# Expert stage: tiles for the up weights, tracking of scattered results, and order of the final sums

A Trainium2 kernel in raw Bass, reviewed for correctness before it was run.

## The reference

~~~python
import numpy as np
import jax
import jax.numpy as jnp
def _softmax(x, axis=-1):
    return jax.nn.softmax(x, axis=axis)
def _gelu(x):
    return jax.nn.gelu(x, approximate=True)
def _silu(x):
    return jax.nn.silu(x)
def _sigmoid(x):
    return jax.nn.sigmoid(x)
def _layernorm(x, axis=-1, eps=1e-05):
    m = jnp.mean(x, axis=axis, keepdims=True)
    v = jnp.var(x, axis=axis, keepdims=True)
    return (x - m) / jnp.sqrt(v + eps)
def _scatter_add(tgt, idx, src, axis=0):
    return tgt.at[idx].add(src)
def _segment_sum(src, seg, n):
    return jax.ops.segment_sum(src, seg, n)
kernel_name = 'mk_lm_tower_d1_tok_ids768_r4_78cf5c'
def setup_inputs(seed: int=0):
    np.random.seed(seed)
    _w = jnp.asarray
    def _rec_inputs():
        import jax
        import jax.numpy as jnp
        _rk = jax.random.key(seed)
        x = jax.random.randint(jax.random.fold_in(_rk, 1), (8, 512), 0, 8000, jnp.int32)
        return x
    x = _rec_inputs()
    def _L0_tok_setup():
        import jax, jax.numpy as jnp
        import numpy as np
        N_QUBITS = 6
        N_LAYERS = 3
        DIM = 1 << N_QUBITS
        VOCAB = 8000
        EMBED = 192
        B, S = (16, 1024)
        def _cnot_perm(control, target):
            idx = np.arange(DIM)
            cbit = idx >> N_QUBITS - 1 - control & 1
            flipped = idx ^ 1 << N_QUBITS - 1 - target
            return np.where(cbit == 1, flipped, idx)
        _idx = np.arange(DIM)
        Z_SIGNS = np.stack([1.0 - 2.0 * (_idx >> N_QUBITS - 1 - q & 1) for q in range(N_QUBITS)], axis=1).astype(np.float32)
        def _apply_ry(state, theta, q):
            T = state.shape[0]
            left, right = (1 << q, 1 << N_QUBITS - 1 - q)
            s = state.reshape(T, left, 2, right)
            c = jnp.cos(theta * 0.5)[:, None, None]
            sn = jnp.sin(theta * 0.5)[:, None, None]
            a0, a1 = (s[:, :, 0, :], s[:, :, 1, :])
            out = jnp.stack([c * a0 - sn * a1, sn * a0 + c * a1], axis=2)
            return out.reshape(T, DIM)
        def _apply_rz(state, theta, q):
            T = state.shape[0]
            left, right = (1 << q, 1 << N_QUBITS - 1 - q)
            s = state.reshape(T, left, 2, right)
            ph = jnp.exp(1j * (theta * 0.5)).astype(state.dtype)[:, None, None]
            out = jnp.stack([jnp.conj(ph) * s[:, :, 0, :], ph * s[:, :, 1, :]], axis=2)
            return out.reshape(T, DIM)
        def _circuit_expvals(params):
            T = params.shape[0]
            state = jnp.zeros((T, DIM), dtype=jnp.complex64).at[:, 0].set(1.0)
            for layer in range(N_LAYERS):
                for q in range(N_QUBITS):
                    state = _apply_ry(state, params[:, layer, q, 0], q)
                    state = _apply_rz(state, params[:, layer, q, 1], q)
                if layer < N_LAYERS - 1:
                    for q in range(N_QUBITS - 1):
                        state = state[:, _cnot_perm(q, q + 1)]
                    if N_QUBITS > 2:
                        state = state[:, _cnot_perm(N_QUBITS - 1, 0)]
            probs = state.real ** 2 + state.imag ** 2
            return probs @ jnp.asarray(Z_SIGNS)
        key = jax.random.key(seed)
        k1, k2, k3, k4 = jax.random.split(key, 4)
        token_ids = jax.random.randint(k1, (B, S), 0, VOCAB)
        quantum_params = jax.random.normal(k2, (VOCAB, N_LAYERS, N_QUBITS, 2), dtype=jnp.float32) * 0.1
        post_w = jax.random.normal(k3, (EMBED, N_QUBITS), dtype=jnp.float32) / np.sqrt(N_QUBITS)
        post_b = jax.random.normal(k4, (EMBED,), dtype=jnp.float32) * 0.01
        return {'token_ids': token_ids, 'quantum_params': quantum_params, 'post_w': post_w, 'post_b': post_b}
    _L0_tok_all = _L0_tok_setup()
    _L0_tok_in = {k: v for k, v in _L0_tok_all.items() if k in ('quantum_params', 'post_w', 'post_b')}
    del _L0_tok_all
    def _L0_attn_setup():
        import math
        import jax, jax.numpy as jnp
        import numpy as np
        B, N, D_IN, D_OUT = (8, 512, 192, 192)
        key = jax.random.key(seed)
        k1, k2, k3 = jax.random.split(key, 3)
        x = jax.random.normal(k1, (B, N, D_IN), dtype=jnp.float32)
        W_qkv = jax.random.normal(k2, (D_IN, 3 * D_OUT), dtype=jnp.float32) * (1.0 / math.sqrt(D_IN))
        b_qkv = jax.random.normal(k3, (3 * D_OUT,), dtype=jnp.float32) * 0.02
        return {'x': x, 'W_qkv': W_qkv, 'b_qkv': b_qkv}
    _L0_attn_all = _L0_attn_setup()
    _L0_attn_in = {k: v for k, v in _L0_attn_all.items() if k in ('W_qkv', 'b_qkv')}
    del _L0_attn_all
    def _L0_ffn_setup():
        import jax, jax.numpy as jnp
        import numpy as np
        B, S, D, H, E, K = (1, 512, 192, 384, 8, 2)
        key = jax.random.key(seed)
        ks = jax.random.split(key, 6)
        scale_d = 1.0 / np.sqrt(D)
        scale_h = 1.0 / np.sqrt(H)
        return {'x': jax.random.normal(ks[0], (B, S, D), dtype=jnp.float32), 'Wg': jax.random.uniform(ks[1], (D, E), minval=-scale_d, maxval=scale_d, dtype=jnp.float32), 'W1': jax.random.uniform(ks[2], (E, D, H), minval=-scale_d, maxval=scale_d, dtype=jnp.float32), 'b1': jax.random.uniform(ks[3], (E, H), minval=-scale_d, maxval=scale_d, dtype=jnp.float32), 'W2': jax.random.uniform(ks[4], (E, H, D), minval=-scale_h, maxval=scale_h, dtype=jnp.float32), 'b2': jax.random.uniform(ks[5], (E, D), minval=-scale_h, maxval=scale_h, dtype=jnp.float32)}
    _L0_ffn_all = _L0_ffn_setup()
    _L0_ffn_in = {k: v for k, v in _L0_ffn_all.items() if k in ('Wg', 'W1', 'b1', 'W2', 'b2')}
    del _L0_ffn_all
    return {'x': x, 'L0_tok_quantum_params': _L0_tok_in['quantum_params'], 'L0_tok_post_w': _L0_tok_in['post_w'], 'L0_tok_post_b': _L0_tok_in['post_b'], 'L0_attn_W_qkv': _L0_attn_in['W_qkv'], 'L0_attn_b_qkv': _L0_attn_in['b_qkv'], 'L0_ffn_Wg': _L0_ffn_in['Wg'], 'L0_ffn_W1': _L0_ffn_in['W1'], 'L0_ffn_b1': _L0_ffn_in['b1'], 'L0_ffn_W2': _L0_ffn_in['W2'], 'L0_ffn_b2': _L0_ffn_in['b2']}
def reference(x, L0_tok_quantum_params, L0_tok_post_w, L0_tok_post_b, L0_attn_W_qkv, L0_attn_b_qkv, L0_ffn_Wg, L0_ffn_W1, L0_ffn_b1, L0_ffn_W2, L0_ffn_b2):
    import jax
    import jax.numpy as jnp
    def _L0_tok_ref(token_ids, quantum_params, post_w, post_b):
        import jax, jax.numpy as jnp
        import numpy as np
        N_QUBITS = 6
        N_LAYERS = 3
        DIM = 1 << N_QUBITS
        VOCAB = 8000
        EMBED = 192
        B, S = (16, 1024)
        def _cnot_perm(control, target):
            idx = np.arange(DIM)
            cbit = idx >> N_QUBITS - 1 - control & 1
            flipped = idx ^ 1 << N_QUBITS - 1 - target
            return np.where(cbit == 1, flipped, idx)
        _idx = np.arange(DIM)
        Z_SIGNS = np.stack([1.0 - 2.0 * (_idx >> N_QUBITS - 1 - q & 1) for q in range(N_QUBITS)], axis=1).astype(np.float32)
        def _apply_ry(state, theta, q):
            T = state.shape[0]
            left, right = (1 << q, 1 << N_QUBITS - 1 - q)
            s = state.reshape(T, left, 2, right)
            c = jnp.cos(theta * 0.5)[:, None, None]
            sn = jnp.sin(theta * 0.5)[:, None, None]
            a0, a1 = (s[:, :, 0, :], s[:, :, 1, :])
            out = jnp.stack([c * a0 - sn * a1, sn * a0 + c * a1], axis=2)
            return out.reshape(T, DIM)
        def _apply_rz(state, theta, q):
            T = state.shape[0]
            left, right = (1 << q, 1 << N_QUBITS - 1 - q)
            s = state.reshape(T, left, 2, right)
            ph = jnp.exp(1j * (theta * 0.5)).astype(state.dtype)[:, None, None]
            out = jnp.stack([jnp.conj(ph) * s[:, :, 0, :], ph * s[:, :, 1, :]], axis=2)
            return out.reshape(T, DIM)
        def _circuit_expvals(params):
            T = params.shape[0]
            state = jnp.zeros((T, DIM), dtype=jnp.complex64).at[:, 0].set(1.0)
            for layer in range(N_LAYERS):
                for q in range(N_QUBITS):
                    state = _apply_ry(state, params[:, layer, q, 0], q)
                    state = _apply_rz(state, params[:, layer, q, 1], q)
                if layer < N_LAYERS - 1:
                    for q in range(N_QUBITS - 1):
                        state = state[:, _cnot_perm(q, q + 1)]
                    if N_QUBITS > 2:
                        state = state[:, _cnot_perm(N_QUBITS - 1, 0)]
            probs = state.real ** 2 + state.imag ** 2
            return probs @ jnp.asarray(Z_SIGNS)
        b, s = token_ids.shape
        params = quantum_params[token_ids.reshape(-1)]
        ev = _circuit_expvals(params)
        emb = ev @ post_w.T + post_b
        return emb.reshape(b, s, -1)
    def _L0_attn_ref(x, W_qkv, b_qkv):
        import math
        import jax, jax.numpy as jnp
        import numpy as np
        B, N, D_IN, D_OUT = (8, 512, 192, 192)
        d_out = D_OUT
        qkv = jnp.einsum('bnd,de->bne', x, W_qkv) + b_qkv
        q = qkv[:, :, :d_out]
        k = qkv[:, :, d_out:2 * d_out]
        v = qkv[:, :, 2 * d_out:3 * d_out]
        scale = 1.0 / math.sqrt(d_out)
        scores = jnp.einsum('bqd,bkd->bqk', q, k) * scale
        attn = jax.nn.softmax(scores, axis=-1)
        context = jnp.einsum('bqk,bkd->bqd', attn, v)
        return context
    def _L0_ffn_ref(x, Wg, W1, b1, W2, b2):
        import jax, jax.numpy as jnp
        import numpy as np
        B, S, D, H, E, K = (1, 512, 192, 384, 8, 2)
        gate_scores = jnp.einsum('bsd,de->bse', x, Wg)
        topk_scores, topk_idx = jax.lax.top_k(gate_scores, K)
        topk_probs = jax.nn.softmax(topk_scores, axis=-1)
        h = jax.nn.gelu(jnp.einsum('bsd,edh->bseh', x, W1) + b1, approximate=False)
        y = jnp.einsum('bseh,eho->bseo', h, W2) + b2
        y_sel = jnp.take_along_axis(y, topk_idx[..., None], axis=2)
        return jnp.sum(topk_probs[..., None] * y_sel, axis=2)
    h = _L0_tok_ref(x, L0_tok_quantum_params, L0_tok_post_w, L0_tok_post_b)
    h = h + _L0_attn_ref(_layernorm(h, axis=-1), L0_attn_W_qkv, L0_attn_b_qkv)
    h = h + _L0_ffn_ref(_layernorm(h, axis=-1), L0_ffn_Wg, L0_ffn_W1, L0_ffn_b1, L0_ffn_W2, L0_ffn_b2)
    return h
_drawn_inputs = setup_inputs
def setup_inputs(seed=0):
    import zlib
    import numpy as np
    out = dict(_drawn_inputs(seed))
    spreads = {}
    factors = {'L0_tok_quantum_params': 3.93,
     'L0_tok_post_b': 5.867,
     'L0_attn_b_qkv': 3.886,
     'L0_ffn_b1': 7.289,
     'L0_ffn_b2': 3.471}
    for name, (base, spread) in spreads.items():
        noise = np.random.default_rng([zlib.crc32(name.encode()), seed]).standard_normal(out[name].shape)
        drawn = base * np.exp(spread * noise) if base else spread * noise
        out[name] = jnp.asarray(drawn.astype(out[name].dtype))
    for name, factor in factors.items():
        out[name] = (out[name] * factor).astype(out[name].dtype)
    return out
~~~

## The kernel before

This version passed the check below.

Parts that the change does not touch are left out, as marked.

~~~python
import itertools
import math
from contextlib import ExitStack
import numpy as np
import concourse.bass as bass
from concourse import mybir
ALU = mybir.AluOpType
ACT = mybir.ActivationFunctionType
AX = mybir.AxisListType
F32 = mybir.dt.float32
I32 = mybir.dt.int32
U32 = mybir.dt.uint32
BF16 = mybir.dt.bfloat16
QUBITS = 6
LAYERS = 3
ANGLES = LAYERS * QUBITS * 2
EPS = 1e-5
ROUNDER = 1.5 * 2.0 ** 23
ROOT_START = 0x5F3759DF
TWO_PI_HIGH = 6.28125
TWO_PI_LOW = 2 * math.pi - TWO_PI_HIGH
PI_BELOW = 3.1415925
CHUNK_BATCHES = (4, 4)
def build(nc, token_ids, angles, emb_two, emb_raw, qkv_w, gate_w, up_w, down_w, out):
    P = 128
    TOKENS = token_ids.shape[0] * token_ids.shape[1]
    BATCHES, SEQ = token_ids.shape
    D = qkv_w.shape[1] // 3
    D1 = D - P
    K1 = D1 + 1
    TILES = SEQ // P
    T = TOKENS // P
    E = gate_w.shape[1]
    HID = up_w.shape[1] // E
    HC = HID // P
    SCALE = 1.0 / math.sqrt(D)
    REGION = TOKENS + P
    STEP = 4
    BLOCKS = 2 * TOKENS // P + E - 1
    STEPS = -(-BLOCKS // STEP)
    ROWS = E * REGION + 2 * STEP * P
    HALF = BATCHES // 2
    ENDS = tuple(range(HALF, BATCHES + 1))
    RUNS = len(ENDS) + 1
    EARLY = (2 * HALF * SEQ - E * (P - 1)) // P // STEP * STEP
    SUMS = 3
    RESULTS = 24
    EARLY_STEPS = EARLY // STEP
    TAIL_FIRST = 2 * STEP
    TAIL_PIECES = 3 * (BATCHES - HALF) - 1
    LAG = 4
    ADDS_FROM = (2 * HALF * SEQ // P + E) // STEP + 4
    WIDE = HC * D + HID
    CHUNKS = len(CHUNK_BATCHES)
    LAST = [sum(CHUNK_BATCHES[:c + 1]) for c in range(CHUNKS)]
    TILE0 = [(LAST[c] - CHUNK_BATCHES[c]) * TILES for c in range(CHUNKS)]
    COUNT = [n * TILES for n in CHUNK_BATCHES]
    CT = max(COUNT)
    CHUNK_START = LAST[0:CHUNKS - 1]
    ANGLE_TILES = (16, 11, 5)
    ANGLE_LAST = [sum(ANGLE_TILES[:p + 1]) for p in range(len(ANGLE_TILES))]
    ANGLE_CHUNK = (0, 1, 1)
    GATHERS_EARLY = 4
    FEATURE_BATCHES = (1, 3, 1, 3)
    FEATURE_LAST = [sum(FEATURE_BATCHES[:p + 1]) for p in range(len(FEATURE_BATCHES))]
    POWERS = CHUNK_BATCHES[0] - 1
    USED = ANGLES - QUBITS
    F = P // TILES
    PU = QUBITS + 1
    UNIT = 2 * QUBITS + 3
    GATE = UNIT + 1
    SHARE, DEST = UNIT + 1, UNIT + 2
    SHIFT = QUBITS + 2
    routed = nc.dram_tensor("routed", (ROWS, F), F32, kind="Internal").ap()
    shares_out = nc.dram_tensor("shares_out", (2 * TOKENS, D), F32, kind="Internal").ap()
    up_rows = nc.dram_tensor("up_rows", (E * F, HID), F32, kind="Internal").ap()
    shares_view = shares_out.rearrange("(k b p j) d -> b p k (j d)", k=2, b=BATCHES, j=TILES)
    ids_view = token_ids.rearrange("b (p j) -> p b j", j=TILES)
    out_view = out.rearrange("b (p j) d -> b p (j d)", j=TILES)
    ctx = ExitStack()
    with ctx:
        def sb(name, shape, dt=F32):
            return ctx.enter_context(nc.sbuf_tensor(name, shape, dt))
        def sem(name):
            return ctx.enter_context(nc.semaphore(name))
        ids = sb("ids", [P, BATCHES, TILES], I32)
        circuit = sb("circuit", [P, T * ANGLES + 4 * USED * CT + QUBITS * (8 + 16) * CT + 32 * CT])
        circuit_room = [circuit[:, :], 0]
        def behind(room, pattern, **sizes):
            size = int(np.prod(list(sizes.values())))
            room[1] += size
            return room[0][:, room[1] - size:room[1]].rearrange(pattern, **sizes)
        theta_all = behind(circuit_room, "p (t a) -> p t a", t=T, a=ANGLES)
        angle_stages = sb("angle_stages", [P, 3, CT, ANGLES])
        turns, turned, folded = [angle_stages[:, i] for i in range(3)]
        sine = behind(circuit_room, "p (c a t) -> p c a t", c=2, a=USED, t=CT)
        cosine = behind(circuit_room, "p (c a t) -> p c a t", c=2, a=USED, t=CT)
        half_pi = sb("half_pi", [P, 1])
        def table(name, *dims):
            return sb(name, [P, int(np.prod(dims)) * CT]), dims
        def circuit_table(*dims):
            return behind(circuit_room, "p (x) -> p x", x=int(np.prod(dims)) * CT), dims
        bloch = circuit_table(QUBITS, 8)
        turn = table("turn", QUBITS, 3)
# ... lines 105 to 180 left out
        wt = sb("wt", [P, 2, P])
        keys_t = sb("keys_t", [P, 3, SEQ])
        queries_t = sb("queries_t", [P, SEQ])
        prob = sb("prob", [P, TILES, SEQ])
        context_t = sb("context_t", [P, P])
        rinv = sb("rinv", [P, TILES])
# ... lines 187 to 191 left out
        rs2 = sb("rs2", [P, TILES])
        half_i = sb("half_i", [P, TILES], I32)
        square = sb("square", [P, TILES])
        scaled = sb("scaled", [P, TILES])
# ... lines 196 to 206 left out
        slot_r = sb("slot_r", [P, 2, TILES])
        slot = sb("slot", [P, BATCHES, 2, TILES], I32)
        rows = sb("rows", [P, BATCHES, 2, TILES, F])
        a2t = sb("a2t", [P, P])
        hres = sb("hres", [P, BATCHES, TILES * D])
        count_i = sb("count_i", [P, RUNS, E], I32)
        ends_of = sb("ends_of", [P, RUNS + 1, E])
        cum = sb("cum", [P, 2, RUNS + 1, E // 2 + E])
# ... lines 215 to 220 left out
        t_sum = sb("t_sum", [P, 2])
        t_i = sb("t_i", [P, 2], I32)
        early_i = sb("early_i", [P, E], I32)
        early_cum = sb("early_cum", [P, 2, E // 2 + E])
        early_skip = sb("early_skip", [P, 3, E - 1])
        early_past = sb("early_past", [P, E - 1])
        early_by = sb("early_by", [P, 3, E - 1])
        early_sum = sb("early_sum", [P, 3])
        t_early = sb("t_early", [P, 3], I32)
        xt = sb("xt", [P, 1, P])
        xb = behind(up_room, "p (m f) -> p m f", m=BLOCKS, f=F)
        up_now = behind(up_room, "p (r h) -> p r h", r=2, h=HID)
        expert_room = [circuit[:, :], 0]
        y = behind(expert_room, "p (n d) -> p n d", n=RESULTS, d=D)
        hid = behind(up_room_1, "p (n h) -> p n h", n=STEP, h=HID)
        up_early = [behind(up_room_1 if s < 4 else expert_room, "p (h) -> p h", h=HID) for s in range(EARLY_STEPS)]
        expert_sums = [prob[:, :, :].rearrange("p j s -> p (j s)")[:, 0:2 * TILES * D].rearrange("p (k x) -> p k x", k=2),
                behind(angle_room, "p (k x) -> p k x", k=2, x=TILES * D),
                form_p[:, :, :, :, :].rearrange("p t i e f -> p (t i e f)")[:, 0:2 * TILES * D].rearrange(
                    "p (k x) -> p k x", k=2)]
        bank_a = ctx.enter_context(nc.psum_tensor("bank_a", [P, TILES, 512], F32))
        bank_b = ctx.enter_context(nc.psum_tensor("bank_b", [P, 2, 512], F32))
        bank_c = ctx.enter_context(nc.psum_tensor("bank_c", [P, 512], F32))
        bank_d = ctx.enter_context(nc.psum_tensor("bank_d", [P, 512], F32))
        ids_in = sem("ids_in")
        angles_in = [sem(f"angles_in{p}") for p in range(len(ANGLE_TILES))]
        small_in = sem("small_in")
        up_in = sem("up_in")
# ... lines 249 to 317 left out
        h2_done = sem("h2_done")
        h2_copied = sem("h2_copied")
        slot_done = sem("slot_done")
        scattered_early = sem("scattered_early")
        scattered_late = sem("scattered_late")
        h2_out = sem("h2_out")
        table_done = sem("table_done")
        early_done = sem("early_done")
        up_out = sem("up_out")
        early_up_in = [sem(f"early_up_in{s}") for s in range(EARLY_STEPS)]
        block_in = [sem(f"block_in{s}") for s in range(STEPS)]
        xt_done = sem("xt_done")
        xt_copied = sem("xt_copied")
        hid_done = sem("hid_done")
        gelu_done = sem("gelu_done")
        y_mm = sem("y_mm")
        y_done = sem("y_done")
        added = [sem(f"added{n}") for n in range(RESULTS)]
        landed = sem("landed")
        up_ready = sem("up_ready")
        sums_in = [sem(f"sums_in{n}") for n in range(SUMS)]
        sum_done = sem("sum_done")
        passed = sem("passed")
        def blocks_of(s):
            return range(s * STEP, min(s * STEP + STEP, BLOCKS))
        def table_of(m):
            return t_early if m < EARLY else t_i
        def tail_piece(m):
            k = 2 * ((m - TAIL_FIRST) // STEP) + m % STEP
            return k + 1 if m >= TAIL_FIRST and m % STEP < 2 and k < TAIL_PIECES else None
        def tail_issued(m):
            done = [tail_piece(n) for n in range(m) if tail_piece(n) is not None]
            turned = HALF + 1 + len([k for k in done if k % 3 == 0])
            return turned, 2 * HALF + len(done) - (turned - HALF - 1)
        def blocks_until(b):
            for end in ENDS:
                if b < end:
                    return min(2 * end * SEQ // P + E - 1, BLOCKS)
        def part_of(b):
            return [b < n for n in FEATURE_LAST].index(True)
        def part_tiles(p):
            c = [FEATURE_LAST[p] <= n for n in LAST].index(True)
            first = (FEATURE_LAST[p] - FEATURE_BATCHES[p]) * TILES
            return c, first, FEATURE_LAST[p] * TILES
        def angle_tiles(p):
            return ANGLE_CHUNK[p], ANGLE_LAST[p] - ANGLE_TILES[p], ANGLE_LAST[p]
        def of(entry, n):
            tensor, dims = entry
            names = "abcd"[0:len(dims)]
            return tensor[:, 0:int(np.prod(dims)) * n].rearrange(
                f"p ({' '.join(names)} t) -> p {' '.join(names)} t", **dict(zip(names, dims)))
        def angle(table, c, layer, gate):
            first = (2 * layer + gate) * QUBITS
            return table[:, c % 2, first:first + QUBITS, 0:COUNT[c]]
        def sin_of(c, layer, gate):
            return angle(sine, c, layer, gate)
        def cos_of(c, layer, gate):
            return angle(cosine, c, layer, gate)
        def hold(eng):
            eng.sem_inc(passed, 1)
        block = ctx.enter_context(nc.Block())
        @block.sync
        def _(sp):
# ... lines 381 to 391 left out
            for e in range(E):
                sp.dma_start(routed[e * REGION:(e + 1) * REGION, :].rearrange("(p n) f -> p n f", p=P),
                             pad_rows[:, :, :]).then_inc(pads_out, 16)
            sp.dma_start(routed[E * REGION:ROWS, :].rearrange("(p n) f -> p n f", p=P),
                         pad_rows[:, 0:2 * STEP, :]).then_inc(pads_out, 16)
            sp.dma_start(wide[:, :, 0:HC * D], down_w.rearrange("p (e x) -> p e x", e=E)).then_inc(down_in, 16)
            sp.wait_ge(up_copied, E)
            sp.dma_start(up_rows.rearrange("(e f) h -> f e h", f=F), wide[0:F, :, HC * D:WIDE]).then_inc(up_out, 16)
            def load_up(m):
                row = sp.value_load(t_early[m:m + 1, 2:3], min_val=0, max_val=(E - 1) * F)
                n = m % STEP
                sp.dma_start(up_early[m // STEP][n * F:(n + 1) * F, :], up_rows[bass.ds(row, F), :]
                             ).then_inc(early_up_in[m // STEP], 16)
            def load_block(m):
                row = sp.value_load(table_of(m)[m:m + 1, 0:1], min_val=0, max_val=ROWS - P)
                sp.dma_start(xb[:, m, :], routed[bass.ds(row, P), :]).then_inc(block_in[m // STEP], 16)
            def load_sums(b):
                if b >= SUMS:
                    sp.wait_ge(sum_done, b - SUMS + 1)
                sp.dma_start(expert_sums[b % SUMS], shares_view[b]).then_inc(sums_in[b % SUMS], 16)
            def store(b):
                sp.wait_ge(sum_done, b + 1)
                sp.dma_start(out_view[b], hres[:, b, :]).then_inc(h2_out, 16)
            sp.wait_ge(early_done, 1)
            sp.wait_ge(up_out, 16)
            sp.wait_ge(scattered_early, 16 * 2 * TILES * HALF)
            for s in range(EARLY_STEPS):
                for m in blocks_of(s):
                    load_block(m)
                for m in blocks_of(s):
                    load_up(m)
            sp.wait_ge(table_done, 1)
            sp.wait_ge(scattered_late, 16 * 2 * TILES * (BATCHES - HALF))
            for m in range(EARLY, BLOCKS):
                load_block(m)
            sp.wait_ge(exp_done, 2 * BATCHES)
            sp.wait_ge(context_done, BATCHES)
            for b in range(BATCHES):
                sp.wait_ge(landed, blocks_until(b))
                load_sums(b)
                if b > 0:
                    store(b - 1)
            store(BATCHES - 1)
            sp.wait_ge(h2_out, 16 * BATCHES)
        @block.gpsimd
        def _(pool):
            steps = [0]
            def step(instruction):
                steps[0] += 1
                instruction.then_inc(pool_step, 1)
            def join():
# ... lines 443 to 448 left out
            def gather_angles(first, last):
                for t in range(first, last):
                    b, j = divmod(t, TILES)
                    p = [t < n for n in ANGLE_LAST].index(True)
                    pool.indirect_dma_start(out=theta_all[:, t, :], out_offset=None, in_=angles,
                                            in_offset=bass.IndirectOffsetOnAxis(ids[:, b, j:j + 1], 0)
                                            ).then_inc(angles_in[p], 16)
            step(pool.memset(minus_half[:, :], -0.5))
# ... lines 457 to 619 left out
            def scatter(b, k, first=0, last=TILES):
                pool.wait_ge(slot_done, b + 1)
                pool.wait_ge(gates_done, b + 1)
                hold(pool)
                for j in range(first, last):
                    pool.indirect_dma_start(
                        out=routed, out_offset=bass.IndirectOffsetOnAxis(slot[:, b, k, j:j + 1], 0),
                        in_=rows[:, b, k, j, :], in_offset=None
                        ).then_inc(scattered_early if b < HALF else scattered_late, 16)
            def constants():
                step(pool.iota(exp_i[:, :], [[1, E]], base=0, channel_multiplier=0))
                pool.wait_ge(ones_done, 1)
                step(pool.affine_select(out=before_f[:, :], in_=ones[:, :], compare_op=ALU.is_gt, fill=0.0, base=0,
                                        pattern=[[1, P]], channel_multiplier=-1))
                pool.wait_ge(rows_clear, 1)
                step(pool.memset(rows[:, :, :, :, UNIT:UNIT + 1], 1.0))
                for k in range(2):
                    step(pool.iota(rows[:, :, k, :, DEST].bitcast(I32), [[SEQ, BATCHES], [1, TILES]], base=k * TOKENS,
                                   channel_multiplier=TILES))
                join()
                step(pool.tensor_copy(exp_f[:, :], exp_i[:, :]))
                step(pool.tensor_copy(before[:, :], before_f[:, :]))
                join()
                pool.sem_inc(const_done, 1)
            gather_angles(COUNT[0], COUNT[0] + GATHERS_EARLY)
            join()
# ... lines 646 to 653 left out
            for b in range(BATCHES):
                if b == 0:
                    scatter(0, 0, 0, 2)
                    rstd1(2)
                    scatter(0, 0, 2, TILES)
                    rstd1(3)
                else:
                    scatter(b, 0)
                if b + 1 < POWERS:
                    rstd2(b + 1)
                scatter(b, 1)
            def all_landed(m):
                pool.wait_ge(added[m % RESULTS], 16 * (m // RESULTS + 1))
                pool.sem_inc(landed, 1)
            for m in range(BLOCKS):
                pool.wait_ge(y_done, m + 1)
                if m >= LAG:
                    all_landed(m - LAG)
                pool.indirect_dma_start(
                    out=shares_out, out_offset=bass.IndirectOffsetOnAxis(xb[:, m, DEST:DEST + 1].bitcast(I32), 0),
                    in_=y[:, m % RESULTS, :], in_offset=None, bounds_check=2 * TOKENS - 1,
                    oob_is_err=False).then_inc(added[m % RESULTS], 16)
            for m in range(BLOCKS - LAG, BLOCKS):
                all_landed(m)
        @block.vector
        def _(dve):
            steps = [0]
            def step(instruction):
                steps[0] += 1
                instruction.then_inc(dve_step, 1)
            def join():
                dve.wait_ge(dve_step, steps[0])
            def quadrants(dst, src, width, done):
# ... lines 687 to 704 left out
            join()
            step(dve.tensor_scalar(lift_mean[:, :], lift_sum[:, :], 1.0 / D, None, ALU.mult))
            join()
            for i in range(2):
                dve.tensor_scalar(lift[:, i, 0:D], lift[:, i, 0:D], lift_mean[:, i:i + 1], None, ALU.subtract
                                  ).then_inc(centered, 1)
            dve.wait_ge(lift_done, 1)
# ... lines 712 to 719 left out
            def reduce_angles(p):
                c, first, last = angle_tiles(p)
                theta = theta_all[:, first:last, 0:USED]
                count, near, fold = [a[:, first - TILE0[c]:last - TILE0[c], 0:USED] for a in (turns, turned, folded)]
                dve.wait_ge(angles_in[p], 16 * (last - first))
                cstep(dve.tensor_scalar(count, theta, 1 / (2 * math.pi), ROUNDER, ALU.mult, ALU.add))
                cjoin()
                cstep(dve.tensor_scalar(count, count, ROUNDER, None, ALU.subtract))
                cjoin()
                cstep(dve.scalar_tensor_tensor(theta, count, -TWO_PI_HIGH, theta, ALU.mult, ALU.add))
                cjoin()
                cstep(dve.scalar_tensor_tensor(theta, count, -TWO_PI_LOW, theta, ALU.mult, ALU.add))
                cjoin()
                dve.tensor_scalar(near, theta, PI_BELOW, -PI_BELOW, ALU.min, ALU.max).then_inc(reduced, 1)
# ... lines 734 to 740 left out
            def rotations(c):
# ... lines 742 to 744 left out
                if c > 0 and n != COUNT[c - 1]:
                    set_constants(n)
                dve.wait_ge(trig_done, 2 * len([p for p in ANGLE_CHUNK if p <= c]))
                s0, c0 = sin_of(c, 0, 0), cos_of(c, 0, 0)
                dve.tensor_copy(r[:, :, 1:8:6], c0.unsqueeze(2).to_broadcast(both_rows))
# ... lines 750 to 982 left out
            join()
            dve.memset(pad_rows[:, :, DEST:DEST + 1].bitcast(I32), 2 * TOKENS).then_inc(pads_ready, 2)
            dve.wait_ge(lifted_done, 1)
            dve.tensor_copy(lqk0[:, :, :], bank_a[:, 0:2, 0:P])
# ... lines 987 to 1007 left out
            dve.tensor_copy(mt1[:, :], bank_c[0:K1, P:2 * P]).then_inc(m2t_copied, 1)
            def weights():
                dve.wait_ge(gram_done, 1)
                quadrants(var2_w, bank_d, GATE + E, weights_done)
                dve.wait_ge(score_rep, 1)
                for i, scale in enumerate((SCALE, 1.0 / D)):
                    dve.tensor_scalar(form_w[:, i],
                                      bank_b[:, 1, i * E * E:(i + 1) * E * E].rearrange("p (a f) -> p a f", a=E),
                                      scale, None, ALU.mult).then_inc(weights_done, 1)
            def form(c, i, m):
                n = COUNT[c]
# ... lines 1019 to 1025 left out
            def variance1(c):
# ... lines 1027 to 1034 left out
                join()
                dve.tensor_scalar(ve1[:, 0:n], var1_s[:, 0:n], EPS, None, ALU.add).then_inc(var1_done, 1)
            def features(p):
                c, first, last = part_tiles(p)
# ... lines 1039 to 1272 left out
            def early_table():
# ... lines 1274 to 1289 left out
                join()
                dve.tensor_tensor(t_early[:, :], early_sum[:, :], own_row[:, :], ALU.add).then_inc(early_done, 1)
            def block_table():
                last = len(ENDS) * E
# ... lines 1294 to 1316 left out
                step(dve.tensor_tensor(base[:, :, :], ends_of[:, 0:RUNS, :],
                                       bound[:, 0:RUNS * E].rearrange("p (r e) -> p r e", e=E), ALU.subtract))
                step(dve.tensor_scalar(past[:, :], bound[:, 1:RUNS * E], own[:, 0:1], None, ALU.is_le))
                join()
                step(dve.scalar_tensor_tensor(base[:, :, :], base[:, :, :], float(P),
# ... lines 1322 to 1330 left out
                join()
                dve.tensor_tensor(t_i[:, :], t_sum[:, :], own_row[:, 0:2], ALU.add).then_inc(table_done, 1)
            for i in range(LAST[0] + 2, BATCHES + 2):
                variance2(i - 2)
# ... lines 1335 to 1344 left out
                if i + 1 < BATCHES:
                    row_max(i + 1, 1)
                    spread_max(i + 1)
                    early_table()
            def add_experts(b):
                dve.wait_ge(h2_copied, 2 * b + 2)
                dve.wait_ge(sums_in[b % SUMS], 16 * (b // SUMS + 1))
                half = TILES // 2 * D
                for k in range(2):
                    for x in (slice(0, half), slice(half, 2 * half)):
                        total = dve.tensor_tensor(hres[:, b, x], hres[:, b, x], expert_sums[b % SUMS][:, k, x], ALU.add)
                        if k == 0:
                            step(total)
                    if k == 0:
                        join()
                total.then_inc(sum_done, 1)
            def expert_up(s):
                if s >= EARLY_STEPS + 2:
                    dve.wait_ge(hid_done, s - 1)
                for n, m in enumerate(blocks_of(s)):
                    r = slice(n * F, (n + 1) * F)
                    first = dve.value_load(t_i[m:m + 1, 1:2], min_val=0, max_val=(E - 1) * WIDE)
                    copied = dve.tensor_copy(up_now[r, s % 2, :], wide_flat[r, bass.ds(first + HC * D, HID)])
                copied.then_inc(up_ready, 1)
            dve.wait_ge(table_done, 1)
            for s in range(EARLY_STEPS, STEPS):
                expert_up(s)
                if s >= ADDS_FROM:
                    add_experts(s - ADDS_FROM)
            for b in range(STEPS - ADDS_FROM, BATCHES):
                add_experts(b)
        @block.scalar
        def _(act):
            def trig(p):
                c, first, last = angle_tiles(p)
                own = slice(first - TILE0[c], last - TILE0[c])
                act.wait_ge(reduced, p + 1)
                act.activation(sine[:, c % 2, :, own], turned[:, own, 0:USED].rearrange("p t f -> p f t"), ACT.Sin
                               ).then_inc(trig_done, 1)
# ... lines 1384 to 1386 left out
            def up_copy(e):
                act.wait_ge(up_done, e + 1)
                act.copy(wide[:, e, HC * D:WIDE], bank_a[:, e % TILES, 0:HID]).then_inc(up_copied, 1)
            def keys_copy(b):
                act.wait_ge(keys_done, b + 1)
# ... lines 1392 to 1398 left out
            def at_copy(b):
                act.wait_ge(at_done, b + 1)
                act.copy(at[:, :], bank_d[:, 0:P] if b == BATCHES - 1 else bank_a[:, 2, 0:P]).then_inc(at_copied, 1)
            def a2t_copy(b):
                act.wait_ge(a2t_done, b + 1)
                act.copy(a2t[:, :], bank_d[:, 0:P] if b > HALF else bank_a[:, 3, 0:P]).then_inc(a2t_copied, 1)
            def softmax(b, h):
                act.wait_ge(st_done, 2 * b + h + 1)
# ... lines 1407 to 1412 left out
            def h2_copy(b, h):
                act.wait_ge(h2_done, 2 * b + h + 1)
                rows_of = hres[:, b, 2 * h * D:2 * (h + 1) * D]
                if b >= HALF:
                    act.copy(rows_of[:, 0:D], bank_d[:, P:P + D])
                    act.copy(rows_of[:, D:2 * D], bank_c[:, 0:D]).then_inc(h2_copied, 1)
                else:
                    act.copy(rows_of.rearrange("p (n d) -> p n d", n=2), bank_a[:, 2:4, 0:D]).then_inc(h2_copied, 1)
            def spread_u(b):
# ... lines 1422 to 1519 left out
            def gelu(m):
                s, n = divmod(m, STEP)
                act.wait_ge(hid_done, s + 1)
                if m >= STEP:
                    act.wait_ge(y_mm, m - STEP + 1)
                act.activation(hid[:, n, :], bank_a[:, n, 0:HID], ACT.Gelu).then_inc(gelu_done, 1)
            def xt_copy(s):
                act.wait_ge(xt_done, s + 1)
                if s > 0:
                    act.wait_ge(hid_done, s)
                act.copy(xt[:, 0, :], bank_d[:, 0:P]).then_inc(xt_copied, 1)
            def weighted(m):
                act.wait_ge(y_mm, m + 1)
                if m >= RESULTS:
                    act.wait_ge(landed, m - RESULTS + 1)
                act.mul(y[:, m % RESULTS, :], bank_b[:, m % 2, 0:D], xb[:, m, SHARE:SHARE + 1]).then_inc(y_done, 1)
            def tail_copy(m):
                k = tail_piece(m)
                if k is not None:
                    b, part = HALF + k // 3, k % 3
                    if part == 0:
                        a2t_copy(b)
                    else:
                        h2_copy(b, part - 1)
            xt_copy(0)
# ... lines 1545 to 1549 left out
            xt_copy(1)
            for m in range(BLOCKS + 1):
                s, n = divmod(m, STEP)
                if m > 0:
                    weighted(m - 1)
                    tail_copy(m - 1)
                if m + STEP - 1 < BLOCKS:
                    gelu(m + STEP - 1)
                if n == STEP - 1 and s + 2 < STEPS:
                    xt_copy(s + 2)
                if m == 2:
                    gap_exponent(BATCHES - 1)
        @block.tensor
        def _(pe):
# ... lines 1564 to 1570 left out
            for i in range(2):
                for at_col, first, m in ((0, i * D, P), (P, i * D + P, D1)):
                    dst = bank_a[0:m, i, at_col:at_col + P]
                    pe.matmul(dst, wqkv0[:, first:first + m], lt0[:, 0, :], start=True, stop=False)
                    pe.matmul(dst, wqkv1[:, first:first + m], lt1[:, 0, :], start=False, stop=True)
            pe.matmul(bank_a[:, 2, 0:D], lt0[:, 1, :], wqkv0[:, 2 * D:3 * D], start=True, stop=False)
            pe.matmul(bank_a[:, 2, 0:D], lt1[:, 1, :], wqkv1[:, 2 * D:3 * D], start=False, stop=True)
            pe.matmul(bank_a[:, 3, 0:E], lt0[:, 0, :], lt0[:, 0, 0:E], start=True, stop=False)
            pe.matmul(bank_a[:, 3, 0:E], lt1[0:D1, 0, :], lt1[0:D1, 0, 0:E], start=False, stop=True
                      ).then_inc(lifted_done, 1)
            pe.wait_ge(lifted_copied, 1)
            pe.matmul(bank_b[:, 0, 0:P], lqk0[:, 0, :], lqk0[:, 1, :], start=True, stop=False)
            pe.matmul(bank_b[:, 0, 0:P], lqk1[:, 0, :], lqk1[:, 1, :], start=False, stop=True).then_inc(score_done, 1)
            pe.wait_ge(m2_centered, 1)
            pe.transpose(bank_c[:, 0:P], m2c[:, 0:P], ident[:, :])
# ... lines 1586 to 1589 left out
            pe.matmul(bank_d[:, GATE:GATE + E], mt0[:, :], wg0[:, :], start=True, stop=False)
            pe.matmul(bank_d[:, GATE:GATE + E], mt1[0:D1, :], wg1[:, :], start=False, stop=True).then_inc(gram_done, 1)
            pe.wait_ge(score_spread, 2)
            pe.wait_ge(ones_done, 1)
# ... lines 1594 to 1603 left out
            def keys(b):
# ... lines 1605 to 1607 left out
                if b >= 2:
                    pe.wait_ge(queries_copied, b if b in CHUNK_START else b - 1)
                for j in range(TILES):
                    mm = pe.transpose(bank_d[:, j * P:(j + 1) * P],
# ... lines 1612 to 1659 left out
            def context(b):
# ... lines 1661 to 1663 left out
                if b >= 2:
                    pe.wait_ge(rank_read, b if b in CHUNK_START else b - 1)
                for k in range(TILES):
                    for j in range(TILES):
# ... lines 1668 to 1690 left out
            def ranks(b):
                pe.wait_ge(const_done, 1)
                pe.wait_ge(mask_done, b + 1)
                pe.wait_ge(t2_copied, b + 1)
                pe.wait_ge(pu_done, b + 1 if b + 1 in CHUNK_START else min(b + 2, BATCHES))
                at_col = P
                count_col = P + TILES * E
# ... lines 1698 to 1720 left out
            def residual(b, h):
                pe.wait_ge(a2t_copied, b + 1)
                pe.wait_ge(t2_copied, b + 4 if b + 4 in CHUNK_START else min(b + 3, BATCHES))
                pe.wait_ge(wt_copied, min(b + 6, BATCHES))
                if 2 * b + h > 0:
# ... lines 1726 to 1815 left out
                    factor(i + 2)
                    keys(i + 2)
                a_transpose(i - 1)
                if LAST[0] + 1 < i:
                    ranks(i - 2)
                both_scores(i, i + 2, 1)
                gram(i - 1)
                a2_transpose(i - 3)
            def first_of(m):
                return pe.value_load(table_of(m)[m:m + 1, 1:2], min_val=0, max_val=(E - 1) * WIDE)
            def block_transpose(s):
                pe.wait_ge(block_in[s], 16 * len(blocks_of(s)))
                if s == 0:
                    pe.wait_ge(queries_copied, BATCHES)
                if s > 0:
                    pe.wait_ge(xt_copied, s)
                if s == 1:
                    pe.wait_ge(t2_copied, BATCHES)
                if s >= 2:
                    turned, summed = tail_issued((s - 2) * STEP + 2)
                    pe.wait_ge(a2t_copied, turned)
                    pe.wait_ge(h2_copied, summed)
                if len(blocks_of(s)) < STEP:
                    pe.transpose(bank_d[0:len(blocks_of(s)) * F, 0:P],
                                 xb[:, s * STEP:BLOCKS, :].rearrange("p n f -> p (n f)"), ident[:, :]).then_inc(xt_done, 1)
                else:
                    pe.transpose(bank_d[:, 0:P], xb[:, s * STEP:(s + 1) * STEP, :].rearrange("p n f -> p (n f)"),
                                 ident[:, :]).then_inc(xt_done, 1)
            def up_proj(s):
                if s < EARLY_STEPS:
                    weights = up_early[s]
                    pe.wait_ge(early_up_in[s], 16 * STEP)
                else:
                    weights = up_now[:, s % 2, :]
                    pe.wait_ge(up_ready, s - EARLY_STEPS + 1)
                pe.wait_ge(xt_copied, s + 1)
                if s == 0:
                    pe.wait_ge(max_done, 2 * BATCHES)
                    pe.wait_ge(t2_copied, BATCHES - 1)
                    pe.wait_ge(a2t_copied, HALF + 1)
                    pe.wait_ge(h2_copied, 2 * HALF)
                if s > 0:
                    pe.wait_ge(gelu_done, s * STEP)
                for c in range(HC):
                    for n in range(len(blocks_of(s))):
                        r = slice(n * F, (n + 1) * F)
                        mm = pe.matmul(bank_a[:, n, c * P:(c + 1) * P], weights[r, c * P:(c + 1) * P], xt[r, 0, :],
                                       start=True, stop=True)
                mm.then_inc(hid_done, 1)
            def down_proj(m):
                first = first_of(m)
# ... lines 1867 to 1869 left out
                if m >= 2:
                    pe.wait_ge(y_done, m - 1)
                for c in range(HC):
                    mm = pe.matmul(bank_b[:, m % 2, 0:D], hid[:, m % STEP, c * P:(c + 1) * P],
                                   wide_flat[:, bass.ds(first + c * D, D)], start=(c == 0), stop=(c == HC - 1))
                mm.then_inc(y_mm, 1)
            pe.wait_ge(early_done, 1)
            pe.wait_ge(down_in, 16)
            block_transpose(0)
# ... lines 1879 to 1884 left out
            block_transpose(1)
            for m in range(BLOCKS):
                s, n = divmod(m, STEP)
                if m == EARLY:
                    pe.wait_ge(table_done, 1)
                down_proj(m)
                if n == 0 and s + 1 < STEPS:
                    up_proj(s + 1)
                if m == 1:
                    ranks(BATCHES - 1)
                if n == 2 and s + 2 < STEPS:
                    block_transpose(s + 2)
                tail(m)
def kernel(x, L0_tok_quantum_params, L0_tok_post_w, L0_tok_post_b, L0_attn_W_qkv, L0_attn_b_qkv, L0_ffn_Wg,
# ... lines 1899 to 1933 left out
    for name in arrays:
        arrays[name] = np.ascontiguousarray(arrays[name])
        aps.append(nc.dram_tensor(name, arrays[name].shape, mybir.dt.from_np(arrays[name].dtype),
                                  kind="ExternalInput").ap())
    out = nc.dram_tensor("out", (x.shape[0], x.shape[1], embed), F32, kind="ExternalOutput").ap()
# ... lines 1939 to 1942 left out
~~~

## The change

The change cuts waiting in the mixture-of-experts stage. Up weights go into a ring of eight tiles: the first three steps are loaded by DMA, and the Vector engine copies the rest from `wide` well ahead of TensorE. The GpSimd relay through `landed` is removed, so ScalarE and the sync engine wait on the `added` semaphores directly, and four results are issued before the last scatter. The sync engine prefetches three batches of sums, the Vector engine does all adds after its weight copies, and table entries are read through a helper that attaches bounds to the loaded value.

~~~diff
--- before.py
+++ after.py
@@ -47,10 +47,11 @@
     RESULTS = 24
     EARLY_STEPS = EARLY // STEP
     TAIL_FIRST = 2 * STEP
     TAIL_PIECES = 3 * (BATCHES - HALF) - 1
-    LAG = 4
-    ADDS_FROM = (2 * HALF * SEQ // P + E) // STEP + 4
+    LOADED_STEPS = 3
+    UP_TILES = 8
+    AHEAD = 4
     WIDE = HC * D + HID
     CHUNKS = len(CHUNK_BATCHES)
     LAST = [sum(CHUNK_BATCHES[:c + 1]) for c in range(CHUNKS)]
     TILE0 = [(LAST[c] - CHUNK_BATCHES[c]) * TILES for c in range(CHUNKS)]
@@ -228,13 +229,13 @@
         early_sum = sb("early_sum", [P, 3])
         t_early = sb("t_early", [P, 3], I32)
         xt = sb("xt", [P, 1, P])
         xb = behind(up_room, "p (m f) -> p m f", m=BLOCKS, f=F)
-        up_now = behind(up_room, "p (r h) -> p r h", r=2, h=HID)
+        up_now = [behind(up_room, "p (h) -> p h", h=HID) for r in range(2)]
         expert_room = [circuit[:, :], 0]
         y = behind(expert_room, "p (n d) -> p n d", n=RESULTS, d=D)
         hid = behind(up_room_1, "p (n h) -> p n h", n=STEP, h=HID)
-        up_early = [behind(up_room_1 if s < 4 else expert_room, "p (h) -> p h", h=HID) for s in range(EARLY_STEPS)]
+        up_now += [behind(up_room_1 if r < 6 else expert_room, "p (h) -> p h", h=HID) for r in range(2, UP_TILES)]
         expert_sums = [prob[:, :, :].rearrange("p j s -> p (j s)")[:, 0:2 * TILES * D].rearrange("p (k x) -> p k x", k=2),
                 behind(angle_room, "p (k x) -> p k x", k=2, x=TILES * D),
                 form_p[:, :, :, :, :].rearrange("p t i e f -> p (t i e f)")[:, 0:2 * TILES * D].rearrange(
                     "p (k x) -> p k x", k=2)]
@@ -323,18 +324,17 @@
         h2_out = sem("h2_out")
         table_done = sem("table_done")
         early_done = sem("early_done")
         up_out = sem("up_out")
-        early_up_in = [sem(f"early_up_in{s}") for s in range(EARLY_STEPS)]
+        early_up_in = [sem(f"early_up_in{s}") for s in range(LOADED_STEPS)]
         block_in = [sem(f"block_in{s}") for s in range(STEPS)]
         xt_done = sem("xt_done")
         xt_copied = sem("xt_copied")
         hid_done = sem("hid_done")
         gelu_done = sem("gelu_done")
         y_mm = sem("y_mm")
         y_done = sem("y_done")
         added = [sem(f"added{n}") for n in range(RESULTS)]
-        landed = sem("landed")
         up_ready = sem("up_ready")
         sums_in = [sem(f"sums_in{n}") for n in range(SUMS)]
         sum_done = sem("sum_done")
         passed = sem("passed")
@@ -348,8 +348,13 @@
         def tail_issued(m):
             done = [tail_piece(n) for n in range(m) if tail_piece(n) is not None]
             turned = HALF + 1 + len([k for k in done if k % 3 == 0])
             return turned, 2 * HALF + len(done) - (turned - HALF - 1)
+        def register(eng, entry, most):
+            return eng.value_load(entry).with_bounds(min_val=0, max_val=most)
+        def all_added(eng, count):
+            for n in range(RESULTS):
+                eng.wait_ge(added[n], 16 * len(range(n, count, RESULTS)))
         def blocks_until(b):
             for end in ENDS:
                 if b < end:
                     return min(2 * end * SEQ // P + E - 1, BLOCKS)
@@ -397,14 +402,14 @@
             sp.dma_start(wide[:, :, 0:HC * D], down_w.rearrange("p (e x) -> p e x", e=E)).then_inc(down_in, 16)
             sp.wait_ge(up_copied, E)
             sp.dma_start(up_rows.rearrange("(e f) h -> f e h", f=F), wide[0:F, :, HC * D:WIDE]).then_inc(up_out, 16)
             def load_up(m):
-                row = sp.value_load(t_early[m:m + 1, 2:3], min_val=0, max_val=(E - 1) * F)
+                row = register(sp, t_early[m:m + 1, 2:3], (E - 1) * F)
                 n = m % STEP
-                sp.dma_start(up_early[m // STEP][n * F:(n + 1) * F, :], up_rows[bass.ds(row, F), :]
+                sp.dma_start(up_now[m // STEP][n * F:(n + 1) * F, :], up_rows[bass.ds(row, F), :]
                              ).then_inc(early_up_in[m // STEP], 16)
             def load_block(m):
-                row = sp.value_load(table_of(m)[m:m + 1, 0:1], min_val=0, max_val=ROWS - P)
+                row = register(sp, table_of(m)[m:m + 1, 0:1], ROWS - P)
                 sp.dma_start(xb[:, m, :], routed[bass.ds(row, P), :]).then_inc(block_in[m // STEP], 16)
             def load_sums(b):
                 if b >= SUMS:
                     sp.wait_ge(sum_done, b - SUMS + 1)
@@ -417,21 +422,29 @@
             sp.wait_ge(scattered_early, 16 * 2 * TILES * HALF)
             for s in range(EARLY_STEPS):
                 for m in blocks_of(s):
                     load_block(m)
-                for m in blocks_of(s):
-                    load_up(m)
+                if s < LOADED_STEPS:
+                    for m in blocks_of(s):
+                        load_up(m)
             sp.wait_ge(table_done, 1)
             sp.wait_ge(scattered_late, 16 * 2 * TILES * (BATCHES - HALF))
             for m in range(EARLY, BLOCKS):
                 load_block(m)
             sp.wait_ge(exp_done, 2 * BATCHES)
             sp.wait_ge(context_done, BATCHES)
-            for b in range(BATCHES):
-                sp.wait_ge(landed, blocks_until(b))
+            all_added(sp, blocks_until(0))
+            for b in range(SUMS):
                 load_sums(b)
-                if b > 0:
-                    store(b - 1)
+            for b in range(SUMS, BATCHES - 1):
+                store(b - SUMS)
+                if blocks_until(b) > blocks_until(b - 1):
+                    all_added(sp, blocks_until(b))
+                load_sums(b)
+            for b in range(BATCHES - 1 - SUMS, BATCHES - 1):
+                store(b)
+            all_added(sp, BLOCKS)
+            load_sums(BATCHES - 1)
             store(BATCHES - 1)
             sp.wait_ge(h2_out, 16 * BATCHES)
         @block.gpsimd
         def _(pool):
@@ -625,8 +638,14 @@
                     pool.indirect_dma_start(
                         out=routed, out_offset=bass.IndirectOffsetOnAxis(slot[:, b, k, j:j + 1], 0),
                         in_=rows[:, b, k, j, :], in_offset=None
                         ).then_inc(scattered_early if b < HALF else scattered_late, 16)
+            def result(m):
+                pool.wait_ge(y_done, m + 1)
+                pool.indirect_dma_start(
+                    out=shares_out, out_offset=bass.IndirectOffsetOnAxis(xb[:, m, DEST:DEST + 1].bitcast(I32), 0),
+                    in_=y[:, m % RESULTS, :], in_offset=None, bounds_check=2 * TOKENS - 1,
+                    oob_is_err=False).then_inc(added[m % RESULTS], 16)
             def constants():
                 step(pool.iota(exp_i[:, :], [[1, E]], base=0, channel_multiplier=0))
                 pool.wait_ge(ones_done, 1)
                 step(pool.affine_select(out=before_f[:, :], in_=ones[:, :], compare_op=ALU.is_gt, fill=0.0, base=0,
@@ -660,22 +679,14 @@
                 else:
                     scatter(b, 0)
                 if b + 1 < POWERS:
                     rstd2(b + 1)
+                if b == BATCHES - 1:
+                    for m in range(AHEAD):
+                        result(m)
                 scatter(b, 1)
-            def all_landed(m):
-                pool.wait_ge(added[m % RESULTS], 16 * (m // RESULTS + 1))
-                pool.sem_inc(landed, 1)
-            for m in range(BLOCKS):
-                pool.wait_ge(y_done, m + 1)
-                if m >= LAG:
-                    all_landed(m - LAG)
-                pool.indirect_dma_start(
-                    out=shares_out, out_offset=bass.IndirectOffsetOnAxis(xb[:, m, DEST:DEST + 1].bitcast(I32), 0),
-                    in_=y[:, m % RESULTS, :], in_offset=None, bounds_check=2 * TOKENS - 1,
-                    oob_is_err=False).then_inc(added[m % RESULTS], 16)
-            for m in range(BLOCKS - LAG, BLOCKS):
-                all_landed(m)
+            for m in range(AHEAD, BLOCKS):
+                result(m)
         @block.vector
         def _(dve):
             steps = [0]
             def step(instruction):
@@ -1358,21 +1369,20 @@
                     if k == 0:
                         join()
                 total.then_inc(sum_done, 1)
             def expert_up(s):
-                if s >= EARLY_STEPS + 2:
-                    dve.wait_ge(hid_done, s - 1)
+                if s >= UP_TILES:
+                    dve.wait_ge(hid_done, s - UP_TILES + 1)
                 for n, m in enumerate(blocks_of(s)):
                     r = slice(n * F, (n + 1) * F)
-                    first = dve.value_load(t_i[m:m + 1, 1:2], min_val=0, max_val=(E - 1) * WIDE)
-                    copied = dve.tensor_copy(up_now[r, s % 2, :], wide_flat[r, bass.ds(first + HC * D, HID)])
+                    first = register(dve, table_of(m)[m:m + 1, 1:2], (E - 1) * WIDE)
+                    copied = dve.tensor_copy(up_now[s % UP_TILES][r, :], wide_flat[r, bass.ds(first + HC * D, HID)])
                 copied.then_inc(up_ready, 1)
             dve.wait_ge(table_done, 1)
-            for s in range(EARLY_STEPS, STEPS):
+            dve.wait_ge(early_done, 1)
+            for s in range(LOADED_STEPS, STEPS):
                 expert_up(s)
-                if s >= ADDS_FROM:
-                    add_experts(s - ADDS_FROM)
-            for b in range(STEPS - ADDS_FROM, BATCHES):
+            for b in range(BATCHES):
                 add_experts(b)
         @block.scalar
         def _(act):
             def trig(p):
@@ -1530,9 +1540,9 @@
                 act.copy(xt[:, 0, :], bank_d[:, 0:P]).then_inc(xt_copied, 1)
             def weighted(m):
                 act.wait_ge(y_mm, m + 1)
                 if m >= RESULTS:
-                    act.wait_ge(landed, m - RESULTS + 1)
+                    act.wait_ge(added[m % RESULTS], 16 * (m // RESULTS))
                 act.mul(y[:, m % RESULTS, :], bank_b[:, m % 2, 0:D], xb[:, m, SHARE:SHARE + 1]).then_inc(y_done, 1)
             def tail_copy(m):
                 k = tail_piece(m)
                 if k is not None:
@@ -1821,9 +1831,9 @@
                 both_scores(i, i + 2, 1)
                 gram(i - 1)
                 a2_transpose(i - 3)
             def first_of(m):
-                return pe.value_load(table_of(m)[m:m + 1, 1:2], min_val=0, max_val=(E - 1) * WIDE)
+                return register(pe, table_of(m)[m:m + 1, 1:2], (E - 1) * WIDE)
             def block_transpose(s):
                 pe.wait_ge(block_in[s], 16 * len(blocks_of(s)))
                 if s == 0:
                     pe.wait_ge(queries_copied, BATCHES)
@@ -1841,14 +1851,13 @@
                 else:
                     pe.transpose(bank_d[:, 0:P], xb[:, s * STEP:(s + 1) * STEP, :].rearrange("p n f -> p (n f)"),
                                  ident[:, :]).then_inc(xt_done, 1)
             def up_proj(s):
-                if s < EARLY_STEPS:
-                    weights = up_early[s]
+                weights = up_now[s % UP_TILES]
+                if s < LOADED_STEPS:
                     pe.wait_ge(early_up_in[s], 16 * STEP)
                 else:
-                    weights = up_now[:, s % 2, :]
-                    pe.wait_ge(up_ready, s - EARLY_STEPS + 1)
+                    pe.wait_ge(up_ready, s - LOADED_STEPS + 1)
                 pe.wait_ge(xt_copied, s + 1)
                 if s == 0:
                     pe.wait_ge(max_done, 2 * BATCHES)
                     pe.wait_ge(t2_copied, BATCHES - 1)
~~~

## The check

The check is the build for the chip, then a run in the instruction-level simulator with its race detector on. The run must end, and the outputs must be finite and agree with the reference within bounds. The ways it can end:

A. it passes
B. a data race: two accesses to the same memory (SBUF, PSUM or DRAM) that nothing orders, a PSUM bank conflict among them
C. a semaphore race: a wait that different increments can meet, or an increment or clear that is not ordered with a wait and can change what the wait sees
D. deadlock or hang: instructions wait on each other for ever, whether the build finds the cycle, the simulator stops, or the run times out
E. NaN or inf turns up in an output or on the way
F. wrong values: finite, but they differ from the reference by more than the check allows
G. a read of memory that was never written or still holds another tile's data, or an access out of bounds
H. the build refuses the kernel: no space, an operand or instruction that the hardware rules do not allow, or a check of the builder such as low-precision accumulation
I. the chip stops the program with an error

## The review, before the run

Sizes: BLOCKS = 71, STEPS = 18, EARLY = 24, EARLY_STEPS = 6, RESULTS = 24, HID = 384, F = 32.

**Tile memory.** `up_now[0..1]` take the 768 columns behind `xb` (2272 columns), as the old `up_now` did. Tiles 2 to 5 and 6 to 7 take the places of the six `up_early` tiles, so no room grows. New is that DMA fills tiles 0 and 1 early. The sync engine has by then passed `sp.wait_ge(up_copied, E)` and `early_done`, and it already loads early `xb` blocks into the same room. Tiles 6 and 7 lie at `circuit[4608:5376]`, behind `y`. The Vector engine now writes them after `table_done`, later than the earlier DMA did.

**Ring reuse.** `expert_up(s)` for s >= 8 waits `hid_done >= s - 7`, which is the end of `up_proj(s - 8)`. For s = 8, 9 and 10 that also covers the DMA fill, because TensorE waited `early_up_in` at 64 first. `up_ready` rises once per step from s = 3, and TensorE waits `s - 2`. Both counts are exact.

**Tables.** For m = 12 to 23 the Vector engine reads `t_early` column 1, the column `first_of` already uses. It waits `table_done` and `early_done`, so its reads of its own writes are covered. The slice ends at most at 7·960 + 576 + 384 = 7680, inside `wide`.

**`y` slots.** `weighted(m)` waits `16 * (m // RESULTS)` on its own slot: 16 for m = 24 to 47 and 32 for m = 48 to 70. DMA m is issued only after `y_done >= m + 1`, hence after DMA m − 24 completed. Two DMAs on one `added` semaphore are therefore never in flight together. A partial count cannot be mistaken, the hazard the Trainium skill's DMA page describes.

**`all_added`.** For count 39, slots 0 to 14 need 32 and slots 15 to 23 need 16. A later DMA may raise a slot further, but only after the awaited one landed. `blocks_until` gives 39 for b < 4, then 47, 55, 63 and 71, and each rise is awaited before its load. Loads of sums beside later scatters also happened before.

**Sums.** Batches 0 to 2 fill three buffers. For b = 3 to 6, `store(b - 3)` waits `sum_done >= b - 2` before its buffer is reloaded. Stores 0 to 3, 4 to 6 and 7 make eight, matching `16 * BATCHES`. Loading `form_p` earlier is still behind `table_done` and `y_done` of block 38.

**Deadlock.** GpSimd now waits `y_done >= 4` before `scatter(7, 1)`. Those four blocks use early loads only, and `ranks(BATCHES - 1)` at m = 1 and `gap_exponent` at m = 2 do not need the second scatter. Late blocks are first needed by `block_transpose(6)` at m = 18. Moving all adds behind the copies closes no cycle, since `expert_up(17)` needs only `hid_done >= 10`.

**Least trust.** `up_proj(3)` at m = 8 now waits for `up_ready`, hence `table_done`; formerly the first wait for `up_ready` was `up_proj(6)` at m = 20. If hidden Vector code before `block_table` waited on TensorE tail work between m = 8 and m = 20, this would hang. Every visible tail product (`a2t`, `h2`) goes to ScalarE and reaches the Vector engine only in `add_experts`. What the table needs from TensorE appears at m <= 1. The hidden lines leave a remainder.

**Builder.** `.with_bounds(min_val=0, max_val=most)` is a new call whose existence the page cannot prove. `landed`, `LAG`, `ADDS_FROM` and `up_early` have no remaining visible users. There are fewer semaphores than before.

**PSUM and numerics.** Banks, matmul groups and arithmetic are untouched. Copied up weights have the same source as the rows in `up_rows`.

Chances: A 75%, B 6%, C 4%, D 6%, E 1%, F 2%, G 1%, H 4%, I 1%.

Forecast: A.

## The result

The version passed the check. It also gave the right result on a Trainium2 chip.

## Why

The version passed the build, the simulator with its race detector, and a run on a Trainium2 chip. The places below are the main ones where the change moved an ordering.

**Ring of eight up tiles.** `expert_up(s)` writes `up_now[s % UP_TILES]` after `dve.wait_ge(hid_done, s - UP_TILES + 1)`. For s = 8 that asks for 1, the end of `up_proj(0)`, the last reader of tile 0. For s = 17 it asks for 10, the end of `up_proj(9)`. Tiles 0 to 2 are first filled by DMA. TensorE takes those with `pe.wait_ge(early_up_in[s], 16 * STEP)`, so `hid_done` covers the fill as well. A target one lower would let the copy overwrite a tile still being read (not run).

**Count of `up_ready`.** It rises once per step from s = 3, and TensorE waits `s - LOADED_STEPS + 1`, which is 1 for s = 3. Had `EARLY_STEPS` stayed in that line, the target for s = 3 would be −2. Such a target would ask for no rise of `up_ready` (not run).

**`y` slots without the relay.** `weighted(m)` waits `16 * (m // RESULTS)` on its own slot, 16 for m = 24 and 32 for m = 48. `result(m)` waits `y_done >= m + 1`. So a slot's next DMA starts only after its previous one has fully landed, and partial counts of two DMAs never mix. The removed relay waited `16 * (m // RESULTS + 1)`. Used in `weighted`, that would ask for DMA m, which itself waits for `weighted(m)`: a hang (not run).

**Sums.** `all_added(sp, 39)` asks 32 of slots 0 to 14 and 16 of the others. Every rise of `blocks_until` (47, 55, 63, 71) is awaited before the load that needs it. `load_sums(b)` from b = 3 on waits `sum_done >= b - 2`, so each of the three buffers has been added before it is filled again. The stores are 0 to 3, 4 to 6 and 7, eight in all, as the last wait expects.

**Results ahead of the last scatter.** On GpSimd, `result(0)` to `result(3)` stand before `scatter(7, 1)`. On the sync engine, the wait for `scattered_late` stands before the loads of blocks 24 and up. On TensorE, `block_transpose(6)` runs in trip m = 18, after `down_proj(18)` and before `down_proj(19)`, and is the first to need a late block. `AHEAD = 4` stays well below that. By the visible lines, `AHEAD = 20` would close a ring. `result(19)` would wait for `down_proj(19)`, that for `block_transpose(6)`, that for late loads, those for `scatter(7, 1)`, which stands behind `result(19)` (not run).

**Adds after all copies.** `expert_up(17)` itself waits for `hid_done >= 10`, and in the visible lines nothing on TensorE, ScalarE or GpSimd waits for `sum_done`. There the sync engine alone does, after all block loads.

**Earlier wait for the table.** `up_proj(3)` now needs `table_done` at m = 8. Much of the code behind that semaphore is left out above. The pass shows that it arrives; the visible lines alone do not prove it.

**Not settled.** The earlier users of the shared rooms are left out, so their order rests on the race detector's silence. The build accepted `.with_bounds`; whether the old form of `value_load` did anything more is not shown. No run measures the effect on speed.

## On a chip

A simulator pass leaves open whether the orders hold under the chip's own DMA timing. The Trainium skill's page "DMA: Bandwidth & Descriptors" says a transfer's engines finish independently and only the full count shows that all data has landed, and the code waits for full counts on each slot. The right result on a chip supports this for that run; it does not cover every timing.

## The review in hindsight

The review forecast a pass, and that was right. Two steps decided it.

The first is "`y` slots". It put real numbers to the wait on `added` (16 for m = 24 to 47, 32 for m = 48 to 70) and showed that two DMAs on one slot never overlap. That closes both the buffer reuse and the semaphore race that removing `landed` could have opened.

The second is "Deadlock". It placed the four early results against `scatter(7, 1)` and found the first need of a late block at `block_transpose(6)`, m = 18.

The place given least trust, `up_proj(3)` waiting for `table_done` at m = 8, was well chosen: it is a cross-engine wait that now comes earlier, and its supply lies mostly in lines left out. The doubt about `.with_bounds` was fair, and the build answered it. The review did not work out how large `AHEAD` could be before the ring closes, but the forecast did not need that.

## What to carry to other kernels

When a relay semaphore is removed and consumers wait on per-slot DMA semaphores directly, compute each target for the first, a middle and the last use, and confirm that a slot's next DMA cannot start before its previous one has landed in full. When work moves ahead of other work on an in-order engine, find the first trip on every other engine that needs what was moved back, and compare it with how far ahead the moved work reaches. When a ring changes its depth or its filler, recompute both waits: the writer's on the last reader, and the reader's count from the first step that the new writer serves.
